# A change to a kernel

A Trainium2 kernel in raw Bass. Each change is traced through the code before it is run; then its result is given, and at the end why.

## The inputs

The reference program's inputs, by name, type and shape:

~~~text
x: float32 [64, 256, 256]
ctx_1024: float32 [64, 77, 256]
g_xattn: float32 [1]
g_ffn: float32 [1]
L0_xattn_Wq: float32 [256, 256]
L0_xattn_Wkv: float32 [256, 512]
L0_xattn_Wfc: float32 [256, 256]
L0_xattn_fc_b: float32 [256]
L0_xattn_qn_w: float32 [64]
L0_xattn_kn_w: float32 [64]
L0_ffn_Wr: float32 [8, 256]
L0_ffn_We: float32 [8, 256, 256]
~~~

## The kernel

This version passes the check below. Parts that the changes do not touch are left out, as marked.

~~~python
from contextlib import ExitStack
import concourse.bass as bass
from concourse import mybir
F32 = mybir.dt.float32
F32R = mybir.dt.float32r
BF16 = mybir.dt.bfloat16
ALU = mybir.AluOpType
ACT = mybir.ActivationFunctionType
AX = mybir.AxisListType
P = 128
B, LQ, D = 64, 256, 256
LK = 77
H, DH = 4, 64
E, TOPK = 8, 2
CAP = int(LQ * TOPK / E * 1.5) + 1
EPS = 1e-5
KC = D // P
BP = 2
PAIRS = B // BP
SUB = LQ // P
T = BP * SUB
TOK = T * P
HK = H * LK
PC = -(-HK // P)
CTX_ROWS = B * LK
BLOCKS = -(-CTX_ROWS // P)
LOAD = 4
# ... lines 28 to 33 stand in the diff
def v_pieces():
    for h in range(H):
        row = h * LK
        while row < (h + 1) * LK:
# ... lines 38 to 41 left out
class Pair:
    def __init__(self, j, c):
        self.n = 2 * j + c
        self.half = j + c // 2
        self.parity = c % 2
class Signal:
    def __init__(self, sem, per_pair, unit=1):
        self.sem, self.per_pair, self.unit = sem, per_pair, unit
    def at(self, pair, k=None):
        return (pair.n * self.per_pair + (self.per_pair if k is None else k)) * self.unit
    def before(self, pair, back=1):
# ... lines 53 to 56 left out
def build(nc, x, ctx_in, g_xattn, g_ffn, Wq, Wkv, Wfc, fc_b, qn_w, kn_w, Wr, We, out):
    es = ExitStack()
    with es:
        def sb(name, shape, dt=F32):
            return es.enter_context(nc.sbuf_tensor(name, shape, dt))
        def bank(name):
            return es.enter_context(nc.psum_tensor(name, [P, 512], F32))
        def sem(name):
            return es.enter_context(nc.semaphore(name))
        def sig(name, per_pair, unit=1):
            return Signal(sem(name), per_pair, unit)
        x_v = x.rearrange("(n b) (q s) d -> n q b (s d)", b=BP, s=SUB)
# ... lines 69 to 77 stand in the diff
        first_weight = sb("first_weight", [P, E])
        minus_half = sb("minus_half", [P, 2 * 8])
        tanh_g = sb("tanh_g", [P, 2])
        bias_bc = sb("bias_bc", [P, D])
        bias_g = sb("bias_g", [P, D])
        qk_w = sb("qk_w", [P, 3])
        stage = sb("stage", [P, 2, E * D])
        stage_r = sb("stage_r", [P, KC, E])
        wq = sb("wq", [P, 2, KC, D], F32R)
        wkv = sb("wkv", [P, 2, KC, 2 * D], F32R)
        wfc = sb("wfc", [P, 2, KC, D], F32R)
        wr = sb("wr", [P, KC, 2, E], F32R)
        we = sb("we", [P, 2, KC, E * D], F32R)
        x_sb = sb("x_sb", [P, 2, T, D])
        ctx_sb = sb("ctx_sb", [P, CTX_HELD, D])
# ... lines 93 to 97 left out
        xn1 = sb("xn1", [P, T, D])
# ... lines 99 to 104 stand in the diff
        k_ve = sb("k_ve", [P, 2, H])
        k_r = sb("k_r", [P, 2, H])
        kn = k_sq
        kT_sb = sb("kT_sb", [P, 3, KC, P])
        kd = sb("kd", [P, BP, KC, 2, LK])
        v_nat = sb("v_nat", [P, V_HELD, 2, D], F32R)
# ... lines 111 to 151 left out
        y = ctx_sb[:, T:2 * T]
        bkA, bkB, bkC, bkD, bkE, bkF = (bank(f"bk{c}") for c in "ABCDEF")
        bkM = [bank("bkM0"), bank("bkM1")]
        lgT_ps = bkC[0:2 * E, :]
        lg_ps = bkC[:, 0:T * 2 * E].rearrange("p (t a e) -> p t a e", a=2, e=E)
# ... lines 157 to 165 stand in the diff
        x2T_bank = [bkF, bkC]
        ROUTE_HALF, GAP_STEP, ROUTE_STEPS = 7, 9, 14
        w_in = sem("w_in")
        stage_in = [sem(f"stage_in{n}") for n in range(6)]
        stage_used = sem("stage_used")
        const_ready = sem("const_ready")
        tanh_ready = sem("tanh_ready")
        hi_ready = sem("hi_ready")
        setup_v = sem("setup_v")
# ... lines 175 to 180 stand in the diff
        rstd1_done = sig("rstd1_done", 1)
# ... lines 182 to 187 left out
        cT_ps, cT_hi, cT_lo = sem("cT_ps"), sem("cT_hi"), sem("cT_lo")
        kv_ps = sem("kv_ps")
        k_sq_done, k_ss_done, k_ve_done, k_r_done = sem("k_sq_done"), sem("k_ss_done"), sem("k_ve_done"), sem("k_r_done")
        kn_done = sem("kn_done")
        v_hi, v_lo = sem("v_hi"), sem("v_lo")
        kT_ps, kT_copied = sem("kT_ps"), sem("kT_copied")
        v_stored = [sem(f"v_stored{i}") for i in range(V_HELD)]
        kT_stored = [sem(f"kT_stored{i}") for i in range(K_HELD)]
# ... lines 196 to 214 left out
        pT_lo = sig("pT_lo", T)
# ... lines 216 to 245 left out
        weights = [
            (chunked(stage[:, 0, KC * D:3 * KC * D], 2 * D), Wkv.rearrange("(k p) f -> p k f", p=P), None, wkv),
            (chunked(stage[:, 0, 0:KC * D], D), Wq.rearrange("(k p) f -> p k f", p=P), None, wq),
            (chunked(stage[:, 0, 3 * KC * D:4 * KC * D], D), Wfc.rearrange("(k p) f -> p k f", p=P),
             tanh_g[:, 0:1], wfc),
            (stage_r[:], Wr.rearrange("e (k p) -> p k e", p=P), None,
# ... lines 252 to 254 left out
        FRONT_WEIGHTS = 4
        UNGATED = 2
        STAGE0_USERS = 3
        SLOTS = T * E // 2
        def block_rows(c):
# ... lines 260 to 269 stand in the diff
            return o_bank[b][:].rearrange("p (m q) -> p m q", m=KC)
# ... lines 271 to 274 left out
        def product(out, pairs):
            terms = [(l[a], r[b]) for l, r in pairs for a, b in SPLIT_TERMS]
            for i, (l, r) in enumerate(terms):
                mm = nc.tensor.matmul(out, l, r, start=(i == 0), stop=(i == len(terms) - 1))
            return mm
        ZEROS, BIAS_G, SETUP_V = 3, 4, 5
# ... lines 281 to 295 left out
        def _(sp):
            def load(pair):
                for used in (xb_done, xn1_done):
                    sp.wait_ge(used.sem, used.before(pair, 2))
                    sp.sem_inc(waits_alone, 1)
                sp.dma_start(x_sb[:, pair.parity].rearrange("p (b s) d -> p b (s d)", b=BP),
                             x_v[pair.n]).then_inc(x_in[pair.parity], 16)
            def load_weights(ns):
                for n in ns:
                    view, src = weights[n][0:2]
                    if n == len(weights) - 1:
                        sp.wait_ge(stage_used, STAGE0_USERS)
                    if src.shape[-1] == E:
                        with nc.allow_non_contiguous_dma("router weights, once"):
                            for k in range(KC):
                                sp.dma_start(view[:, k], src[:, k]).then_inc(stage_in[n], 16)
                    else:
                        sp.dma_start(view, src).then_inc(stage_in[n], 16)
            def load_ctx(g):
# ... lines 315 to 331 stand in the diff
                                 (bias_bc[:], fc_b.partition_broadcast(P)),
                                 (qk_w[0:DH, 0:1], qn_w.rearrange("(d o) -> d o", o=1)),
                                 (qk_w[DH:P, 0:1], qn_w.rearrange("(d o) -> d o", o=1)),
# ... lines 335 to 376 stand in the diff
                    h = slice(j * DH, (j + 1) * DH)
                    for m in range(KC):
                        sp.dma_start(kd[h, :, m, j], kT_of[f.n][h, :, m]).then_inc(kd_in.sem, 16)
            def put_v(f):
                sp.wait_ge(o_ps.sem, o_ps.before(f))
                sp.sem_inc(waits_alone, 1)
                for block, row, k, n, h in V_PIECES:
                    for a in range(2):
                        sp.dma_start(vf[row:row + n, a * BP:(a + 1) * BP, block, (h % 2) * DH:(h % 2 + 1) * DH].bitcast(F32),
                                     v_of[f.n][k:k + n, a, :, h * DH:(h + 1) * DH]).then_inc(v_put.sem, 16)
            def store(pair, b):
                for t in range(b * SUB, (b + 1) * SUB):
                    sp.wait_ge(y_done[t].sem, y_done[t].at(pair))
                    sp.sem_inc(waits_alone, 1)
                sp.dma_start(out_v[pair.n][:, b], y[:, b * SUB:(b + 1) * SUB].rearrange("p s d -> p (s d)")
                             ).then_inc(y_out[b].sem, 16)
# ... lines 393 to 411 stand in the diff
        @block.gpsimd
        def _(pool):
            pool.memset(ident[:], 0.0).then_inc(const_ready, 1)
# ... lines 415 to 428 left out
            def ln1(f):
                pool.wait_ge(var1_done.sem, var1_done.at(f))
                pool.wait_ge(xn1_done.sem, xn1_done.before(f))
                pow_m_half(rstd1[:], ve1[:], T, P).then_inc(rstd1_done.sem, 1)
            def make_xb(f, t):
                pool.wait_ge(setup_v, BIAS_G)
                pool.wait_ge(x1_done.sem, x1_done.before(f))
                nc.gpsimd.tensor_tensor(xb[:, t], x_sb[:, f.parity, t], bias_g[:], ALU.add
                                        ).then_inc(xb_done.sem, 1)
# ... lines 438 to 441 left out
            def k_rsqrt(c):
                rows, at = block_rows(c), c % 2
                pool.wait_ge(k_ss_done, c + 1)
                nc.gpsimd.tensor_scalar(k_ve[0:rows, at], k_ss[0:rows, at], 1.0 / DH, EPS, ALU.mult, ALU.add
                                        ).then_inc(k_ve_done, 1)
                pool.wait_ge(k_ve_done, c + 1)
# ... lines 448 to 458 stand in the diff
                pow_m_half(q_r[:].rearrange("p t h -> p (t h)")[:, half], q_ve[:, half], SUB * H, P
                           ).then_inc(q_r_done.sem, 1)
            def normalise(f, t):
                pool.wait_ge(p_inv_done.sem, p_inv_done.at(f, t + 1))
                pr = probs[:, t, 0:HK].rearrange("p (h k) -> p h k", k=LK)
                nc.gpsimd.tensor_tensor(pr, pr, p_inv[:, t].unsqueeze(2).to_broadcast([P, H, LK]), ALU.mult
                                        ).then_inc(probs_done.sem, 1)
# ... lines 466 to 480 left out
            def slots(m, p, f):
                if f:
                    ln1(f)
                if m:
# ... lines 485 to 490 stand in the diff
                    make_xb(f, 0)
                    q_rsqrt(f, 0)
                    q_rsqrt(f, 1)
                    make_xb(f, 1)
# ... lines 495 to 497 left out
                    normalise(f, 1)
                    normalise(f, 2)
                    normalise(f, 3)
                if m:
# ... lines 502 to 519 stand in the diff
                for t in range(T):
                    normalise(f, t)
            def fill():
                first_round(Pair(0, 0), Pair(0, 1))
# ... lines 524 to 528 left out
        def _(act):
            def gates():
                act.wait_ge(w_in, 16 * 7)
                nc.scalar.activation(tanh_g[:], tanh_g[:], ACT.Tanh).then_inc(tanh_ready, 1)
                act.wait_ge(tanh_ready, 1)
            def weights_hi(ns):
                for n in ns:
                    view, src, scale, w = weights[n]
                    act.wait_ge(stage_in[n], 16 * (KC if src.shape[-1] == E else 1))
                    if scale is None:
                        nc.scalar.activation(w[:, 0], view, ACT.Copy).then_inc(hi_ready, 1)
                    else:
                        nc.scalar.activation(w[:, 0], view, ACT.Copy, scale=scale).then_inc(hi_ready, 1)
            def copy(dst, src, **kw):
                return nc.scalar.activation(dst, src, ACT.Copy, **kw)
            def ln1(f):
                act.wait_ge(shift1_done.sem, shift1_done.at(f))
                act.wait_ge(xT_ps.sem, xT_ps.before(f))
                act.wait_ge(qT_ps.sem, qT_ps.before(f))
                for t in range(T):
                    nc.scalar.activation(xn1[:, t], x_sb[:, f.parity, t], ACT.Identity,
                                         scale=rstd1[:, t:t + 1], bias=shift1[:, t:t + 1]
                                         ).then_inc(xn1_done.sem, 1)
            def ln2(p):
                act.wait_ge(shift2_done.sem, shift2_done.at(p))
                act.wait_ge(x2T_ps.sem, x2T_ps.before(p))
                for t in range(T):
                    nc.scalar.activation(xn2[:, t], x1[:, p.parity, t], ACT.Identity,
                                         scale=rstd2[:, t:t + 1], bias=shift2[:, t:t + 1]
                                         ).then_inc(xn2_done.sem, 1)
            def ctx_hi(c):
                rows, at = block_rows(c), c % 2
                act.wait_ge(cT_ps, c + 1)
# ... lines 562 to 577 stand in the diff
                act.wait_ge(kT_ps, c + 1)
# ... lines 579 to 610 stand in the diff
                copy(xT[:, 0, k], front_bank(f, k)[:]).then_inc(xT_hi.sem, 1)
# ... lines 612 to 653 left out
            def experts(m, c):
# ... lines 655 to 658 left out
                for i in range(2):
                    e = 2 * (c % (E // 2)) + i
                    ins = nc.scalar.activation(a_out[:, t % 2, (e // 4) * 2 + i],
                                               bkM[1][:, i * D:(i + 1) * D], ACT.Copy,
                                               scale=gate[:, m.parity, t, e:e + 1])
                ins.then_inc(a_ready.sem, 1)
            def chunk(k, m, p):
                pair, c = chunk_of(k, m, p)
                if pair:
                    experts(pair, c)
            def slot(k, m, p, f):
# ... lines 670 to 679 stand in the diff
                        xT_part(f, 0)
# ... lines 681 to 692 left out
                        q_part(f, 0)
# ... lines 694 to 699 stand in the diff
                        q_part(f, 1)
# ... lines 701 to 725 left out
                if k == 15:
                    chunk(k, m, p)
# ... lines 728 to 743 stand in the diff
                xT_part(g, 1)
# ... lines 745 to 754 stand in the diff
                exps(f, 0)
# ... lines 756 to 772 left out
        def _(dve):
# ... lines 774 to 776 left out
            def gated_constants():
                dve.wait_ge(tanh_ready, 1)
                nc.vector.tensor_scalar(bias_g[:], bias_bc[:], tanh_g[:, 0:1], None, ALU.mult
                                        ).then_inc(setup_v, 1)
                nc.vector.scalar_tensor_tensor(out=qk_w[:, 2:3], in0=qk_w[:, 0:1], scalar=float(DH) ** -0.5,
                                               in1=qk_w[:, 1:2], op0=ALU.mult, op1=ALU.mult
                                               ).then_inc(setup_v, 1)
            def weights_lo(ns):
                for n in ns:
                    view, _, scale, w = weights[n]
                    dve.wait_ge(hi_ready, n + 1)
                    if scale is None:
                        nc.vector.tensor_tensor(w[:, 1], view, w[:, 0].bitcast(F32), ALU.subtract
                                                ).then_inc(stage_used, 1)
                    else:
                        nc.vector.scalar_tensor_tensor(out=w[:, 1], in0=view, scalar=scale,
# ... lines 793 to 799 stand in the diff
                                               op0=ALU.mult, op1=ALU.subtract).then_inc(stage_used, 1)
            def lo(dst, src, hi):
                return nc.vector.tensor_tensor(dst, src, hi.bitcast(F32), ALU.subtract)
            def layernorm_stats(pair, src, stats, mv, ve, stats_done, var_done, tiles):
                for t in tiles:
                    nc.vector.bn_stats(stats[:, t], src[:, t]).then_inc(stats_done.sem, 1)
                for t in tiles:
                    dve.wait_ge(stats_done.sem, stats_done.at(pair, t + 1))
                    dve.sem_inc(waits_alone, 1)
                    nc.vector.bn_aggr(mv[:, t], stats[:, t]).then_inc(var_done.sem, 1)
                if tiles[-1] == T - 1:
                    dve.wait_ge(var_done.sem, var_done.at(pair, T))
                    nc.vector.tensor_scalar(ve[:], mv[:, :, 1], EPS, None, ALU.add).then_inc(var_done.sem, 1)
            def ln1(f):
                dve.wait_ge(x_in[f.parity], 16 * f.half + 16)
                dve.wait_ge(xn1_done.sem, xn1_done.before(f))
                layernorm_stats(f, x_sb[:, f.parity], stats1, mv1, ve1, stats1_done, var1_done, range(T))
# ... lines 817 to 819 left out
            def ln1_shift(f):
                dve.wait_ge(rstd1_done.sem, rstd1_done.at(f))
                shift(mv1, rstd1, shift1[:]).then_inc(shift1_done.sem, 1)
            def ln2_shift(p):
                dve.wait_ge(rstd2_done.sem, rstd2_done.at(p))
                shift(mv2, rstd2, shift2[:]).then_inc(shift2_done.sem, 1)
# ... lines 826 to 837 left out
            def ctx_lo(c):
# ... lines 839 to 845 stand in the diff
                dve.wait_ge(k_sq_done, c + 1)
                if c > 1:
                    dve.wait_ge(k_ve_done, c - 1)
                nc.vector.tensor_reduce(k_ss[0:rows, c % 2], k_sq[0:rows, c % 3].rearrange("k (h d) -> k h d", d=DH),
# ... lines 850 to 882 stand in the diff
            def q_sums(f, i):
# ... lines 884 to 904 left out
            def inverse(f, t):
                dve.wait_ge(exp_done.sem, exp_done.at(f, t + 1))
                nc.vector.reciprocal(p_inv[:, t], p_sum[:, t]).then_inc(p_inv_done.sem, 1)
# ... lines 908 to 999 left out
            def chunk(k, m, p):
                pair, c = chunk_of(k, m, p)
                if pair:
                    experts(pair, c)
            def slot(k, m, p, f):
                if k == 0:
                    if p:
                        o_part(p, 1)
# ... lines 1008 to 1013 stand in the diff
                    if f:
                        ln1_shift(f)
# ... lines 1016 to 1028 stand in the diff
                        q_mean(f, 0)
                    chunk(k, m, p)
# ... lines 1031 to 1064 left out
                if k == 14:
# ... lines 1066 to 1071 left out
                    chunk(k, m, p)
# ... lines 1073 to 1094 stand in the diff
                xT_part(g, 1)
# ... lines 1096 to 1111 stand in the diff
                route(p, 0)
                inverse(f, 1)
                route(p, 1)
                inverse(f, 2)
# ... lines 1116 to 1130 left out
        def _(pe):
            pe.wait_ge(const_ready, 4 + E + 3)
            def moe(m, c):
# ... lines 1134 to 1142 left out
                product(bkM[c % 2][:], [
                    ([lhs[:, a, k, t * P:(t + 1) * P] for a in range(2)],
                     [we[:, a, k, ep * 512:(ep + 1) * 512] for a in range(2)]) for k in range(KC)]).then_inc(moe_ps.sem, 1)
            def fc(p, i):
                pe.wait_ge(o_lo.sem, o_lo.at(p, i + 1))
                for t in range(2 * i, 2 * i + 2):
                    mm = product(fc_bank[i][:, (t % 2) * D:(t % 2 + 1) * D], [
                        ([oT[:, a, m, t * P:(t + 1) * P] for a in range(2)],
# ... lines 1151 to 1197 stand in the diff
                    pe.wait_ge(x1_done.sem, x1_done.before(f))
                for k in range(KC):
                    for t in range(T):
                        tr = pe.transpose(front_bank(f, k)[:, t * P:(t + 1) * P], xn1[:, t, k * P:(k + 1) * P],
                                          ident[:])
                    tr.then_inc(xT_ps.sem, 1)
# ... lines 1204 to 1210 left out
            def q_transpose(f, i):
                pe.wait_ge(q_nat_done.sem, q_nat_done.at(f, i + 1))
                pe.wait_ge(q_sq_done.sem, q_sq_done.at(f, i + 1))
                for m in range(KC):
                    for j in range(SUB):
                        tr = pe.transpose(qT_half(f, i)[:, m, j * P:(j + 1) * P],
# ... lines 1217 to 1222 stand in the diff
                    mm = pe.matmul(s_bank[t][:, m * 2 * LK:(m + 1) * 2 * LK], qT[:, m, t * P:(t + 1) * P],
                                   kd[:, t // SUB, m].rearrange("p j k -> p (j k)"), start=True, stop=True)
                mm.then_inc(s_ps.sem, 1)
            def p_transpose(f, t):
                pe.wait_ge(probs_done.sem, probs_done.at(f, t + 1))
                for c in range(PC):
                    tr = pe.transpose(s_bank[t][:, c * P:(c + 1) * P], probs[:, t, c * P:(c + 1) * P], ident[:])
                tr.then_inc(pT_ps.sem, 1)
            def attend(f, m, b, p):
                if m == 0:
                    pe.wait_ge(v_put.sem, v_put.at(f))
                    pe.wait_ge(pT_lo.sem, pT_lo.at(f, SUB * (b + 1)))
# ... lines 1235 to 1258 left out
            def logits_transpose(p):
                pe.wait_ge(lgT_copied.sem, lgT_copied.at(p))
                pe.sem_inc(waits_alone, 1)
                for t in range(T):
                    tr = pe.transpose(lg_ps[:, t].rearrange("p a e -> p (a e)"), lgT[:, t * P:(t + 1) * P],
                                      ident[0:2 * E, 0:2 * E])
                tr.then_inc(lg_done.sem, 1)
            def positions(p):
# ... lines 1267 to 1269 left out
                pe.matmul(pos_ps[:, 0:BP * E], before[:], mk[:, 1], start=False, stop=True)
                pe.matmul(pos_ps[:, BP * E:], upto[:], mk[:, 0], start=True, stop=False)
                pe.matmul(pos_ps[:, BP * E:], before[:], mk[:, 1], start=False, stop=True).then_inc(pos_done.sem, 1)
            def slot(k, m, p, f):
# ... lines 1274 to 1282 stand in the diff
                    if f:
                        q(f, 0)
                    if p:
# ... lines 1286 to 1291 stand in the diff
                    if f:
# ... lines 1293 to 1315 left out
                    attend(f, 1, 0, p)
# ... lines 1317 to 1353 stand in the diff
                scores(f, 0)
# ... lines 1355 to 1389 left out
~~~

## The check

Each version is built for the chip and then run in the instruction-level simulator with its race detector on. The run must end, and the outputs must be finite and agree with the reference within bounds. A version can fail by a data race, a semaphore race, a deadlock, NaN or inf, wrong values, a read of memory that it has not written, or a refusal by the build. The simulator fills memory that was never written with NaN and refuses most reads of bytes that still belong to an earlier tile.

## Change 1, to the kernel above

~~~diff
--- before.py
+++ after.py
@@ -28,6 +28,7 @@
 V_HELD = 3
 K_HELD = 3
 CTX_HELD = 2 * LOAD
+FILL_BLOCKS = 13
 SPLIT_TERMS = ((0, 0), (0, 1), (1, 0))
 BIG = 3.0e38
 V_BLOCKS = ((0, 0), (1, 0), (1, 1), (2, 1))
@@ -69,9 +70,9 @@
         out_v = out.rearrange("(n b) (q s) d -> n q b (s d)", b=BP, s=SUB)
         ctx_rows = ctx_in.rearrange("b k d -> (b k) d")
         kT_d = nc.dram_tensor("kT_rows", (P, KC, CTX_ROWS), F32, kind="Internal").ap()
-        v_d = nc.dram_tensor("v_rows", (2, CTX_ROWS, D), F32, kind="Internal").ap()
+        v_d = nc.dram_tensor("v_rows", (CTX_ROWS, 2, D), F32, kind="Internal").ap()
         kT_of = kT_d.rearrange("p m (n b k) -> n p b m k", b=BP, k=LK)
-        v_of = v_d.rearrange("a (n b k) d -> n k a b d", b=BP, k=LK)
+        v_of = v_d.rearrange("(n b k) a d -> n k a b d", b=BP, k=LK)
         ident = sb("ident", [P, P])
         before = sb("before", [P, P], BF16)
         upto = sb("upto", [P, P], BF16)
@@ -99,6 +100,7 @@
         q_nat = xn1
         xb = sb("xb", [P, T, D])
         xT = sb("xT", [P, 2, KC, TOK], F32R)
+        ctx_late = sb("ctx_late", [P, 2, D])
         cT = sb("cT", [P, 2, 2, KC, P], F32R)
         k_sq = sb("k_sq", [P, 3, D])
         k_ss = sb("k_ss", [P, 2, H])
@@ -157,9 +159,7 @@
         pos_ps = bkC[:, T * 2 * E:T * 3 * E]
         front_banks = [bkA, bkB]
         front_banks_in_fill = [bkM[0], bkM[1]]
-        cT_bank = [bkA, bkB]
-        kT_bank = [bkF, bkC]
-        kv_bank = [bkD, bkE, bkM[0], bkM[1]]
+        kv_banks_in_fill = [bkD, bkE, bkM[0], bkM[1]]
         s_bank = [bkA, bkB, bkD, bkE]
         o_bank = [bkF, bkC]
         fc_bank = [bkA, bkB]
@@ -175,6 +175,7 @@
         waits_alone = sem("waits_alone")
         x_in = [sem("x_in0"), sem("x_in1")]
         ctx_in_sem = [sem("ctx_in0"), sem("ctx_in1")]
+        ctx_late_in = [sem("ctx_late_in0"), sem("ctx_late_in1")]
         y_out = [sig("y_out0", 1, 16), sig("y_out1", 1, 16)]
         stats1_done = sig("stats1_done", 4)
         var1_done = sig("var1_done", 5)
@@ -260,10 +261,33 @@
             return min(P, CTX_ROWS - c * P)
         def stored(c, held):
             return 16 * (c // held + 1)
-        HI_AT = {3: 1, 5: 2, 7: 3}
-        EXPERT_HI_AT = {10 + i: divmod(i, E // 2) for i in range(KC * (E // 2))}
-        LAST_WEIGHT_LOAD = 8
-        LN1_STATS, LN1_SHIFT, LN1_ROWS = 1, 3, 4
+        def in_fill(c):
+            return c < FILL_BLOCKS
+        def cT_psum(c):
+            bank = ((bkF, bkC)[c % 2] if in_fill(c) else bkE)
+            return bank[:, 0:KC * P].rearrange("p (k r) -> p k r", k=KC)
+        def kT_psum(c):
+            bank = kv_bank(c) if in_fill(c) else bkE
+            return bank[:, 0:KC * P].rearrange("p (m r) -> p m r", m=KC)
+        def kv_bank_of(c):
+            if not in_fill(c):
+                return 0
+            return 2 + c % 2 if c >= TWO_BANKS else c % 4
+        def kv_bank(c):
+            return kv_banks_in_fill[kv_bank_of(c)]
+        def kv_bank_user_before(c):
+            same = [b for b in range(c) if kv_bank_of(b) == kv_bank_of(c)]
+            return same[-1] if same else None
+        def ctx_rows_of(c):
+            return ctx_sb[:, c % CTX_HELD] if in_fill(c) else ctx_late[:, c % 2]
+        def block_of(f):
+            c = FILL_BLOCKS - 1 + f.n
+            return c if 1 <= f.n and c < BLOCKS else None
+        def last_block(f):
+            return ((f.n + 1) * BP * LK - 1) // P
+        TWO_BANKS, SCORE_BLOCK = 8, 10
+        HI_AT = {1: 1, 6: 2, 7: 3}
+        LN1_STATS, LN1_SHIFT, LN1_ROWS = 1, 2, 2
         def p_chunks(t):
             return s_bank[t][:, 0:PC * P].rearrange("p (c q) -> p c q", c=PC)
         def o_half(b):
@@ -315,17 +339,20 @@
                 if g > 1:
                     sp.wait_ge(cT_ps, (g - 1) * LOAD)
                     sp.sem_inc(waits_alone, 1)
-                n = min(LOAD, CTX_ROWS // P - g * LOAD)
+                n = min(LOAD, FILL_BLOCKS - g * LOAD)
                 at = g * LOAD % CTX_HELD
                 first_row = g * LOAD * P
                 sp.dma_start(ctx_sb[:, at:at + n],
                              ctx_rows[first_row:first_row + n * P].rearrange("(j p) d -> p j d", p=P)
                              ).then_inc(ctx_in_sem[g % 2], 16)
-                if (g + 1) * LOAD > CTX_ROWS // P and CTX_ROWS % P:
-                    sp.dma_start(ctx_sb[0:CTX_ROWS % P, at + n], ctx_rows[CTX_ROWS // P * P:]
-                                 ).then_inc(ctx_in_sem[g % 2], 16)
+            def load_late(c):
+                sp.wait_ge(cT_ps, c - 1)
+                sp.sem_inc(waits_alone, 1)
+                rows = block_rows(c)
+                sp.dma_start(ctx_late[0:rows, c % 2], ctx_rows[c * P:c * P + rows]).then_inc(ctx_late_in[c % 2], 16)
             load_weights([0])
             load_ctx(0)
+            load(Pair(0, 0))
             with nc.allow_non_contiguous_dma("small one-time loads"):
                 for dst, src in ((tanh_g[:, 0:1], g_xattn.partition_broadcast(P)),
                                  (tanh_g[:, 1:2], g_ffn.partition_broadcast(P)),
@@ -335,42 +362,30 @@
                                  (qk_w[0:DH, 1:2], kn_w.rearrange("(d o) -> d o", o=1)),
                                  (qk_w[DH:P, 1:2], kn_w.rearrange("(d o) -> d o", o=1))):
                     sp.dma_start(dst, src).then_inc(w_in, 16)
+            load_weights([1])
             load_ctx(1)
-            load(Pair(0, 0))
-            load_weights(range(1, FRONT_WEIGHTS + 1))
+            load_weights(range(UNGATED, FRONT_WEIGHTS))
             load(Pair(0, 1))
+            load_weights([FRONT_WEIGHTS])
             def store_v(c):
                 rows, at = block_rows(c), c % V_HELD
                 sp.wait_ge(v_lo, c + 1)
                 sp.sem_inc(waits_alone, 1)
-                for a in range(2):
-                    sp.dma_start(v_d[a, c * P:c * P + rows], v_nat[0:rows, at, a].bitcast(F32)
-                                 ).then_inc(v_stored[at], 16)
+                sp.dma_start(v_d[c * P:c * P + rows], v_nat[0:rows, at].bitcast(F32)).then_inc(v_stored[at], 16)
             def store_kT(c):
                 rows, at = block_rows(c), c % K_HELD
                 sp.wait_ge(kT_copied, c + 1)
                 sp.sem_inc(waits_alone, 1)
                 sp.dma_start(kT_d[:, :, c * P:c * P + rows], kT_sb[:, at, :, 0:rows]).then_inc(kT_stored[at], 16)
-            def all_stored():
-                sp.wait_ge(setup_v, ZEROS)
-                sp.sem_inc(waits_alone, 1)
-                for c in range(BLOCKS - V_HELD, BLOCKS):
-                    sp.wait_ge(v_stored[c % V_HELD], 2 * stored(c, V_HELD))
-                    sp.sem_inc(waits_alone, 1)
-                for c in range(BLOCKS - K_HELD, BLOCKS):
-                    sp.wait_ge(kT_stored[c % K_HELD], stored(c, K_HELD))
-                    sp.sem_inc(waits_alone, 1)
-            def contexts():
-                for i in range(BLOCKS + 2):
-                    if i < BLOCKS:
-                        store_v(i)
-                    if i >= 2:
-                        store_kT(i - 2)
-                    if i % LOAD == 0 and (i // LOAD + 2) * LOAD < BLOCKS:
-                        load_ctx(i // LOAD + 2)
-                    if i == LAST_WEIGHT_LOAD:
-                        load_weights([len(weights) - 1])
+            def stored_until(last):
+                for c in range(last - 2, last + 1):
+                    if c >= 0:
+                        sp.wait_ge(kT_stored[c % K_HELD], stored(c, K_HELD))
+                        sp.sem_inc(waits_alone, 1)
+                        sp.wait_ge(v_stored[c % V_HELD], stored(c, V_HELD))
+                        sp.sem_inc(waits_alone, 1)
             def put_k(f):
+                stored_until(last_block(f))
                 sp.wait_ge(s_ps.sem, s_ps.before(f))
                 sp.sem_inc(waits_alone, 1)
                 for j in range(2):
@@ -393,19 +408,38 @@
             def step(m, p, f, ahead):
                 if ahead:
                     load(ahead)
+                    if block_of(ahead):
+                        load_late(block_of(ahead))
                 if f:
                     put_k(f)
                     put_v(f)
                 store(m, 0)
+                if f and block_of(f):
+                    store_v(block_of(f))
+                    store_kT(block_of(f))
                 store(m, 1)
             def fill():
-                contexts()
-                all_stored()
-                put_k(Pair(0, 0))
-                put_v(Pair(0, 0))
+                for i in range(FILL_BLOCKS + 2):
+                    if i < FILL_BLOCKS:
+                        store_v(i)
+                    if i >= 2:
+                        store_kT(i - 2)
+                    if i % LOAD == 0 and (i // LOAD + 2) * LOAD < FILL_BLOCKS:
+                        load_ctx(i // LOAD + 2)
+                    if i == 6:
+                        sp.wait_ge(setup_v, ZEROS)
+                        sp.sem_inc(waits_alone, 1)
+                        put_k(Pair(0, 0))
+                        put_v(Pair(0, 0))
+                    if i == 9:
+                        load_weights([len(weights) - 1])
+                        load_late(block_of(Pair(0, 1)))
+                load_late(block_of(Pair(0, 2)))
                 load(Pair(0, 2))
                 put_k(Pair(0, 1))
                 put_v(Pair(0, 1))
+                store_v(block_of(Pair(0, 1)))
+                store_kT(block_of(Pair(0, 1)))
             pipeline(sp, fill, step)
             for b in range(BP):
                 sp.wait_ge(y_out[b].sem, 16 * PAIRS)
@@ -448,11 +482,6 @@
                 if c > 1:
                     pool.wait_ge(kn_done, c - 1)
                 pow_m_half(k_r[0:rows, at], k_ve[0:rows, at], H, rows).then_inc(k_r_done, 1)
-            def contexts():
-                for c in range(BLOCKS):
-                    k_rsqrt(c)
-                    if c == LN1_STATS:
-                        ln1(Pair(0, 0))
             def q_rsqrt(f, i):
                 pool.wait_ge(q_ve_done.sem, q_ve_done.at(f, i + 1))
                 half = slice(i * SUB * H, (i + 1) * SUB * H)
@@ -485,6 +514,8 @@
                     finish_tile(m, 0)
                 if p:
                     ln2(p)
+                if f and block_of(f):
+                    k_rsqrt(block_of(f))
                 if m:
                     finish_tile(m, 1)
                 if f:
@@ -502,18 +533,28 @@
                     finish_tile(m, 2)
                     finish_tile(m, 3)
             def first_round(f, g):
-                contexts()
-                make_xb(f, 0)
+                k_rsqrt(0)
+                k_rsqrt(1)
+                ln1(f)
+                k_rsqrt(2)
+                k_rsqrt(3)
+                q_rsqrt(f, 0)
+                k_rsqrt(4)
+                q_rsqrt(f, 1)
+                for c in range(5, SCORE_BLOCK):
+                    k_rsqrt(c)
                 ln1(g)
-                q_rsqrt(f, 0)
-                q_rsqrt(f, 1)
-                for t in (1, 3, 2):
+                for t in range(T):
+                    if SCORE_BLOCK + t < FILL_BLOCKS:
+                        k_rsqrt(SCORE_BLOCK + t)
+                    normalise(f, t)
+                for t in range(T):
                     make_xb(f, t)
-                for t in range(T):
-                    normalise(f, t)
             def second_round(p, f):
                 ln2(p)
                 q_rsqrt(f, 0)
+                if block_of(f):
+                    k_rsqrt(block_of(f))
                 q_rsqrt(f, 1)
                 for t in range(T):
                     make_xb(f, t)
@@ -562,16 +603,16 @@
                 if c > 1:
                     act.wait_ge(kv_ps, c - 1)
                 copy(cT[:, at, 0, :, 0:rows],
-                     cT_bank[at][:, 0:KC * P].rearrange("p (k r) -> p k r", k=KC)[:, :, 0:rows]).then_inc(cT_hi, 1)
+                     cT_psum(c)[:, :, 0:rows]).then_inc(cT_hi, 1)
             def kv(c):
                 rows = block_rows(c)
-                bank = kv_bank[c % 4][0:rows]
+                bank = kv_bank(c)[0:rows]
                 act.wait_ge(kv_ps, c + 1)
                 if c > 2:
                     act.wait_ge(kT_ps, c - 2)
                 nc.scalar.activation(k_sq[0:rows, c % 3], bank[:, 0:D], ACT.Square).then_inc(k_sq_done, 1)
                 if c >= V_HELD:
-                    act.wait_ge(v_stored[c % V_HELD], 2 * stored(c - V_HELD, V_HELD))
+                    act.wait_ge(v_stored[c % V_HELD], stored(c - V_HELD, V_HELD))
                 copy(v_nat[0:rows, c % V_HELD, 0], bank[:, D:2 * D]).then_inc(v_hi, 1)
             def kT_part(c):
                 rows = block_rows(c)
@@ -579,32 +620,20 @@
                 if c >= K_HELD:
                     act.wait_ge(kT_stored[c % K_HELD], stored(c - K_HELD, K_HELD))
                 copy(kT_sb[:, c % K_HELD, :, 0:rows],
-                     kT_bank[c % 2][:, 0:KC * P].rearrange("p (m r) -> p m r", m=KC)[:, :, 0:rows],
+                     kT_psum(c)[:, :, 0:rows],
                      scale=qk_w[:, 2:3]).then_inc(kT_copied, 1)
-            def expert_hi(k, ep):
-                act.wait_ge(stage_in[FRONT_WEIGHTS + k], 16)
-                pair = slice(ep * 2 * D, (ep + 1) * 2 * D)
-                nc.scalar.activation(we[:, 0, k, pair], stage[:, 1 - k, pair], ACT.Copy, scale=tanh_g[:, 1:2]
-                                     ).then_inc(hi_ready, 1)
-            def contexts():
-                ctx_hi(0)
-                weights_hi([0])
-                gates()
-                for i in range(BLOCKS + 2):
-                    if i + 1 < BLOCKS:
+            def contexts(blocks):
+                for i in blocks:
+                    if i + 1 < FILL_BLOCKS:
                         ctx_hi(i + 1)
-                    if i < BLOCKS:
-                        kv(i)
                     if i == 2:
                         act.wait_ge(setup_v, SETUP_V)
                     if i >= 2:
                         kT_part(i - 2)
+                    if i < FILL_BLOCKS:
+                        kv(i)
                     if i in HI_AT:
                         weights_hi([HI_AT[i]])
-                    if i in EXPERT_HI_AT:
-                        expert_hi(*EXPERT_HI_AT[i])
-                    if i == LN1_ROWS:
-                        ln1(Pair(0, 0))
             def xT_part(f, k):
                 act.wait_ge(xT_ps.sem, xT_ps.at(f, k + 1))
                 act.wait_ge(q_ps.sem, q_ps.before(f))
@@ -670,10 +699,14 @@
                 if k == 0 and p:
                     o_part(p, 1)
                 if k == 1:
+                    if f and block_of(f):
+                        ctx_hi(block_of(f))
                     chunk(k, m, p)
                 if k == 3:
                     if f:
                         ln1(f)
+                        if block_of(f):
+                            kv(block_of(f))
                     chunk(k, m, p)
                 if k == 4:
                     if f:
@@ -694,6 +727,8 @@
                 if k == 7:
                     if f:
                         q(f, 1)
+                        if block_of(f):
+                            kT_part(block_of(f))
                     chunk(k, m, p)
                 if k == 8:
                     if f:
@@ -728,16 +763,27 @@
                     if f:
                         o_part(f, 0)
             def first_round(f, g):
-                contexts()
+                ctx_hi(0)
+                weights_hi([0])
+                gates()
+                contexts(range(0, 2))
+                ln1(f)
+                contexts(range(2, 3))
                 xT_part(f, 0)
                 xT_part(f, 1)
+                contexts(range(3, 4))
                 q(f, 0)
+                contexts(range(4, 5))
                 q(f, 1)
                 q_part(f, 0)
+                contexts(range(5, 6))
                 q_part(f, 1)
+                contexts(range(6, SCORE_BLOCK))
                 ln1(g)
                 for t in range(T):
                     exps(f, t)
+                    contexts(range(SCORE_BLOCK + t, SCORE_BLOCK + t + 1))
+                contexts(range(SCORE_BLOCK + T, FILL_BLOCKS + 2))
                 for t in range(T):
                     pT_part(f, t)
                 xT_part(g, 0)
@@ -745,10 +791,17 @@
                 o_part(f, 0)
             def second_round(p, f):
                 o_part(p, 1)
+                if block_of(f):
+                    ctx_hi(block_of(f))
                 q(f, 0)
+                if block_of(f):
+                    kv(block_of(f))
+                weights_hi([FRONT_WEIGHTS, FRONT_WEIGHTS + 1])
                 q(f, 1)
                 q_part(f, 0)
                 ln2(p)
+                if block_of(f):
+                    kT_part(block_of(f))
                 q_part(f, 1)
                 x2T_part(p, 0)
                 x2T_part(p, 1)
@@ -793,7 +846,7 @@
                                                        in1=w[:, 0].bitcast(F32), op0=ALU.mult,
                                                        op1=ALU.subtract).then_inc(stage_used, 1)
             def expert_lo(k, ep):
-                dve.wait_ge(hi_ready, FRONT_WEIGHTS + k * (E // 2) + ep + 1)
+                dve.wait_ge(hi_ready, FRONT_WEIGHTS + k + 1)
                 pair = slice(ep * 2 * D, (ep + 1) * 2 * D)
                 nc.vector.scalar_tensor_tensor(out=we[:, 1, k, pair], in0=stage[:, 1 - k, pair],
                                                scalar=tanh_g[:, 1:2], in1=we[:, 0, k, pair].bitcast(F32),
@@ -839,7 +892,7 @@
                 rows, at = block_rows(c), c % 2
                 dve.wait_ge(cT_hi, c + 1)
                 lo(cT[:, at, 1, :, 0:rows],
-                   cT_bank[at][:, 0:KC * P].rearrange("p (k r) -> p k r", k=KC)[:, :, 0:rows], cT[:, at, 0, :, 0:rows]
+                   cT_psum(c)[:, :, 0:rows], cT[:, at, 0, :, 0:rows]
                    ).then_inc(cT_lo, 1)
             def kv(c):
                 rows = block_rows(c)
@@ -850,33 +903,24 @@
                                         AX.X, ALU.add).then_inc(k_ss_done, 1)
                 dve.wait_ge(v_hi, c + 1)
                 v = v_nat[0:rows, c % V_HELD]
-                lo(v[:, 1], kv_bank[c % 4][0:rows, D:2 * D], v[:, 0]).then_inc(v_lo, 1)
+                lo(v[:, 1], kv_bank(c)[0:rows, D:2 * D], v[:, 0]).then_inc(v_lo, 1)
             def k_scale(c):
                 rows = block_rows(c)
                 dve.wait_ge(k_r_done, c + 1)
                 nc.vector.tensor_tensor(
                     kn[0:rows, c % 3].rearrange("k (h d) -> k h d", d=DH),
-                    kv_bank[c % 4][0:rows, 0:D].rearrange("k (h d) -> k h d", d=DH),
+                    kv_bank(c)[0:rows, 0:D].rearrange("k (h d) -> k h d", d=DH),
                     k_r[0:rows, c % 2].unsqueeze(2).to_broadcast([rows, H, DH]), ALU.mult).then_inc(kn_done, 1)
-            def contexts():
-                weights_lo([0])
-                ctx_lo(0)
-                gated_constants()
-                for i in range(BLOCKS + 1):
-                    if i + 1 < BLOCKS:
+            def contexts(blocks):
+                for i in blocks:
+                    if i + 1 < FILL_BLOCKS:
                         ctx_lo(i + 1)
-                    if i >= 1:
+                    if 1 <= i < FILL_BLOCKS + 1:
                         k_scale(i - 1)
-                    if i < BLOCKS:
+                    if i < FILL_BLOCKS:
                         kv(i)
-                    if i - 1 in HI_AT:
-                        weights_lo([HI_AT[i - 1]])
-                    if i - 1 in EXPERT_HI_AT:
-                        expert_lo(*EXPERT_HI_AT[i - 1])
-                    if i == LN1_STATS:
-                        ln1(Pair(0, 0))
-                    if i == LN1_SHIFT:
-                        ln1_shift(Pair(0, 0))
+                    if i in HI_AT:
+                        weights_lo([HI_AT[i]])
             def xT_part(f, k):
                 dve.wait_ge(xT_hi.sem, xT_hi.at(f, k + 1))
                 lo(xT[:, 1, k], front_bank(f, k)[:], xT[:, 0, k]).then_inc(xT_lo.sem, 1)
@@ -1008,6 +1052,8 @@
                     chunk(k, m, p)
                     if f:
                         ln1(f)
+                if k == 1 and f and block_of(f):
+                    ctx_lo(block_of(f))
                 if k == 2:
                     if p:
                         residual(p, 0)
@@ -1016,13 +1062,18 @@
                     if p:
                         residual(p, 1)
                     chunk(k, m, p)
-                if k == 3 and p:
-                    ln2_shift(p)
+                if k == 3:
+                    if p:
+                        ln2_shift(p)
+                    if f and block_of(f):
+                        kv(block_of(f))
                 if k == 4:
                     if f:
                         xT_part(f, 0)
                         xT_part(f, 1)
                     chunk(k, m, p)
+                if k == 5 and f and block_of(f):
+                    k_scale(block_of(f))
                 if k == 6:
                     if f:
                         q_sums(f, 0)
@@ -1073,22 +1124,32 @@
                     if f:
                         o_part(f, 0)
             def first_round(f, g):
-                contexts()
+                weights_lo([0])
+                ctx_lo(0)
+                gated_constants()
+                contexts(range(0, 2))
+                ln1(f)
+                contexts(range(2, 3))
+                ln1_shift(f)
                 xT_part(f, 0)
                 xT_part(f, 1)
+                contexts(range(3, 4))
                 q_sums(f, 0)
                 q_mean(f, 0)
-                ln1(g)
+                contexts(range(4, 5))
                 q_sums(f, 1)
                 q_mean(f, 1)
+                contexts(range(5, SCORE_BLOCK))
+                ln1(g)
+                row_max(f, 0)
                 ln1_shift(g)
-                row_max(f, 0)
-                row_max(f, 1)
-                row_max(f, 2)
-                inverse(f, 0)
-                row_max(f, 3)
+                contexts(range(SCORE_BLOCK, SCORE_BLOCK + 1))
                 for t in range(1, T):
-                    inverse(f, t)
+                    row_max(f, t)
+                    contexts(range(SCORE_BLOCK + t, SCORE_BLOCK + t + 1))
+                    inverse(f, t - 1)
+                contexts(range(SCORE_BLOCK + T, FILL_BLOCKS + 1))
+                inverse(f, T - 1)
                 for t in range(T):
                     pT_part(f, t)
                 xT_part(g, 0)
@@ -1096,16 +1157,28 @@
                 o_part(f, 0)
             def second_round(p, f):
                 o_part(p, 1)
+                if block_of(f):
+                    ctx_lo(block_of(f))
                 q_sums(f, 0)
                 q_mean(f, 0)
+                if block_of(f):
+                    kv(block_of(f))
                 residual(p, 0)
                 residual(p, 1)
+                if block_of(f):
+                    k_scale(block_of(f))
                 q_sums(f, 1)
                 q_mean(f, 1)
                 ln2_shift(p)
-                row_max(f, 0)
+                for ep in range(E // 2):
+                    expert_lo(0, ep)
+                expert_lo(1, 0)
+                expert_lo(1, 1)
                 x2T_part(p, 0)
                 x2T_part(p, 1)
+                row_max(f, 0)
+                expert_lo(1, 2)
+                expert_lo(1, 3)
                 for t in range(1, T):
                     row_max(f, t)
                 inverse(f, 0)
@@ -1151,47 +1224,44 @@
                          [wfc[:, a, m] for a in range(2)]) for m in range(KC)])
                 mm.then_inc(fc_ps.sem, 1)
             def ctx_transpose(c):
-                rows, at = block_rows(c), c % 2
-                g = c // LOAD
-                if c % LOAD == 0:
-                    last = (g + 1) * LOAD > CTX_ROWS // P
-                    pe.wait_ge(ctx_in_sem[g % 2], 16 * (g // 2 + 1 + (1 if last and CTX_ROWS % P else 0)))
-                if c > 1:
-                    pe.wait_ge(cT_lo, c - 1)
+                rows = block_rows(c)
+                if in_fill(c):
+                    if c % LOAD == 0:
+                        pe.wait_ge(ctx_in_sem[c // LOAD % 2], 16 * (c // LOAD // 2 + 1))
+                    if c > 1:
+                        pe.wait_ge(cT_lo, c - 1)
+                else:
+                    pe.wait_ge(ctx_late_in[c % 2], 16 * ((c - FILL_BLOCKS) // 2 + 1))
+                    pe.wait_ge(pT_lo.sem, pT_lo.at(Pair(0, c - FILL_BLOCKS)))
                 for k in range(KC):
-                    tr = pe.transpose(cT_bank[at][:, k * P:k * P + rows], ctx_sb[0:rows, c % CTX_HELD, k * P:(k + 1) * P],
+                    tr = pe.transpose(cT_psum(c)[:, k, 0:rows], ctx_rows_of(c)[0:rows, k * P:(k + 1) * P],
                                       ident[0:rows, 0:rows])
                 tr.then_inc(cT_ps, 1)
             def kv(c):
                 rows, at = block_rows(c), c % 2
                 pe.wait_ge(cT_lo, c + 1)
-                if c > 3:
-                    pe.wait_ge(kn_done, c - 3)
-                    pe.wait_ge(v_lo, c - 3)
-                product(kv_bank[c % 4][0:rows, :], [
+                other = kv_bank_user_before(c)
+                if other is not None:
+                    pe.wait_ge(kT_copied, other + 1)
+                product(kv_bank(c)[0:rows, :], [
                     ([cT[:, at, a, k, 0:rows] for a in range(2)],
                      [wkv[:, a, k] for a in range(2)]) for k in range(KC)]).then_inc(kv_ps, 1)
             def k_transpose(c):
                 rows = block_rows(c)
                 pe.wait_ge(kn_done, c + 1)
-                if c > 1:
-                    pe.wait_ge(kT_copied, c - 1)
+                pe.wait_ge(v_lo, c + 1)
                 for m in range(KC):
-                    tr = pe.transpose(kT_bank[c % 2][:, m * P:m * P + rows], kn[0:rows, c % 3, m * P:(m + 1) * P],
+                    tr = pe.transpose(kT_psum(c)[:, m, 0:rows], kn[0:rows, c % 3, m * P:(m + 1) * P],
                                       ident[0:rows, 0:rows])
                 tr.then_inc(kT_ps, 1)
-            def contexts():
-                for _ in range(17):
-                    pe.matmul(bkF[:, 0:P], ident[:], ident[:], start=True, stop=True)
-                ctx_transpose(0)
-                pe.wait_ge(stage_used, 1)
-                for i in range(BLOCKS + 2):
-                    if i + 1 < BLOCKS:
+            def contexts(blocks):
+                for i in blocks:
+                    if i + 1 < FILL_BLOCKS:
                         ctx_transpose(i + 1)
-                    if i < BLOCKS:
+                    if 2 <= i < FILL_BLOCKS + 2:
+                        k_transpose(i - 2)
+                    if i < FILL_BLOCKS:
                         kv(i)
-                    if i >= 2:
-                        k_transpose(i - 2)
             def x_transpose(f):
                 pe.wait_ge(xn1_done.sem, xn1_done.at(f))
                 if f.n != 1:
@@ -1217,6 +1287,10 @@
                                           q_nat[:, 2 * i + j, m * P:(m + 1) * P], ident[:])
                 tr.then_inc(qT_ps.sem, 1)
             def scores(f, t):
+                if t == 2 and block_of(f):
+                    pe.wait_ge(v_lo, block_of(f) + 1)
+                if t == 3 and block_of(f):
+                    pe.wait_ge(kT_copied, block_of(f) + 1)
                 pe.wait_ge(kd_in.sem, kd_in.at(f))
                 pe.wait_ge(qT_done.sem, qT_done.at(f, 1 if t == 0 else SUB))
                 for m in range(KC):
@@ -1274,9 +1348,13 @@
                 pair, c = chunk_of(k, m, p)
                 if pair:
                     moe(pair, c)
+                if k == 0 and f and block_of(f):
+                    ctx_transpose(block_of(f))
                 if k == 1 and p:
                     fc(p, 0)
                     fc(p, 1)
+                if k == 2 and f and block_of(f):
+                    kv(block_of(f))
                 if k == 3 and f:
                     x_transpose(f)
                 if k == 5:
@@ -1286,6 +1364,8 @@
                         x2_transpose(p, 0)
                         x2_transpose(p, 1)
                 if k == 6 and f:
+                    if block_of(f):
+                        k_transpose(block_of(f))
                     q_transpose(f, 0)
                     q(f, 1)
                 if k == 7:
@@ -1317,37 +1397,47 @@
                 if k == 15 and f:
                     attend(f, 0, 1, p)
                     attend(f, 1, 1, p)
-            def keep_busy(n):
-                for _ in range(n):
-                    pe.matmul(bkF[:], wkv[:, 0, 0, 0:P], wkv[:, 0, 0], start=True, stop=True)
             def first_round(f, g):
-                contexts()
+                for _ in range(17):
+                    pe.matmul(bkA[:, 0:P], ident[:], ident[:], start=True, stop=True)
+                ctx_transpose(0)
+                pe.wait_ge(stage_used, 1)
+                contexts(range(0, 3))
+                x_transpose(f)
+                contexts(range(3, 4))
                 pe.wait_ge(stage_used, UNGATED)
-                pe.wait_ge(setup_v, ZEROS)
-                x_transpose(f)
                 q(f, 0)
+                contexts(range(4, 5))
                 q(f, 1)
                 q_transpose(f, 0)
+                contexts(range(5, 6))
                 q_transpose(f, 1)
-                pe.wait_ge(kT_copied, BLOCKS)
-                keep_busy(6)
-                pe.wait_ge(v_lo, BLOCKS)
+                contexts(range(6, SCORE_BLOCK))
+                pe.wait_ge(kT_copied, TWO_BANKS - 2)
                 for t in range(T):
                     scores(f, t)
+                contexts(range(SCORE_BLOCK, FILL_BLOCKS + 2))
+                pe.wait_ge(kT_copied, FILL_BLOCKS)
                 x_transpose(g)
-                for t in range(T):
-                    keep_busy(3)
+                pe.wait_ge(setup_v, ZEROS)
+                for t in range(T):
                     p_transpose(f, t)
                 for b in range(BP):
                     attend(f, 0, b, None)
                     attend(f, 1, b, None)
+                if block_of(g):
+                    ctx_transpose(block_of(g))
             def second_round(p, f):
                 q(f, 0)
+                if block_of(f):
+                    kv(block_of(f))
                 pe.wait_ge(stage_used, FRONT_WEIGHTS)
                 fc(p, 0)
                 fc(p, 1)
                 q(f, 1)
                 q_transpose(f, 0)
+                if block_of(f):
+                    k_transpose(block_of(f))
                 q_transpose(f, 1)
                 x2_transpose(p, 0)
                 x2_transpose(p, 1)
~~~

### Trace

1. Hunks in order.
 - Constants: FILL_BLOCKS = 13. DRAM `v_rows` becomes (row, a, d).
 - Tiles: new `ctx_late` [P,2,256] F32, 2 KiB per partition.
 - Banks: cT moves to bkF/bkC in the fill. kv uses bkD, bkE, bkM0, bkM1 by c % 4, then bkM0/bkM1 from c = 8. kT shares its kv bank. Late blocks use bkE (cT, kT) and bkD (kv).
 - Semaphores: new `ctx_late_in[2]`.
 - Helpers: `block_of`, `last_block`, `stored_until`, HI_AT = {1,6,7}, SCORE_BLOCK = 10.
 - SP: load order, one v store per block, `put_k` waits for stored blocks, late loads in `step`.
 - Pool: `contexts` is gone; `k_rsqrt` is interleaved with ln1, q_rsqrt and normalise.
 - ACT: `contexts(blocks)` does ctx_hi, kT_part, kv; ln1 is called from `first_round`; expert weights go hi in the second round.
 - DVE: `contexts(blocks)` does ctx_lo, k_scale, kv; ln1 and ln1_shift are called from `first_round`.
 - PE: `contexts(blocks)` is split around x_transpose, q and scores; v_lo is waited for in k_transpose.

2. Ranges. CTX_ROWS = 64·77 = 4928, BLOCKS = 39. `block_of` gives 13 for n = 1, 14 for n = 2 and 38 for n = 26, then None. `last_block` gives 1, 2, 3 for n = 0, 1, 2; 32 for n = 26; 38 for n = 31. Every pair reads blocks already stored on SP's path, and 154 rows touch at most three blocks, which `range(last - 2, last + 1)` covers.

3. v store. The new rearrange "(n b k) a d -> n k a b d" keeps the index order that `put_v` uses. One DMA per block replaces two, and ACT's wait changes from `2 * stored(...)` to `stored(...)`: 16 per use. Store c+3 can be issued only after ACT has seen store c complete, so increments of two DMAs on one semaphore do not mix.

4. Fill context loads. At i = 0, 8 < 13 issues load_ctx(2). At i = 4, 12 < 13 issues load_ctx(3) with n = 1 after cT_ps ≥ 8. At i = 8 nothing is issued. PE's wait for block 12 is ctx_in_sem[1] ≥ 32, from groups 1 and 3. The counts agree.

5. kv bank sharing. Does kT overwrite k or v while either is being read? k_transpose waits `kn_done, c + 1` and `v_lo, c + 1`. DVE's v_lo follows v_hi, and its k_ss waits for k_sq_done, so all readers have finished. Reuse: block 8 has other = 6 and needs kT_copied ≥ 7. PE issues k_transpose(6) before kv(8) in i = 8, and ACT does kT_part(6) before kv(8). That ordering holds. The Trainium skill's PSUM page asks for guarding by bank rather than address, and these waits cover the whole bank.

6. Scores in the fill use bkD and bkE. Their last kv users are blocks 4 and 5, and `kT_copied, TWO_BANKS - 2` is 6, which covers both. x_transpose(g) waits kT_copied ≥ 13; the lines of `front_bank` are left out.

7. The start of `first_round`, where three engines interleave ln1 with contexts, by hand.
 ACT: ctx_hi(0) makes cT_hi 1. weights_hi([0]) and gates follow. contexts(range(0, 2)): i = 0 does ctx_hi(1) and kv(0); i = 1 does ctx_hi(2), kv(1), weights_hi([1]). cT_hi is now 3. Next is `ln1(f)`, whose first line is `act.wait_ge(shift1_done.sem, shift1_done.at(f))`. For n = 0, `at` is a full pair's count, above zero. Only afterwards comes `contexts(range(2, 3))`, whose first instruction group is ctx_hi(3).

8. DVE over the same stretch: weights_lo([0]), ctx_lo(0), gated_constants. contexts(range(0, 2)): i = 0 does ctx_lo(1), kv(0); i = 1 does ctx_lo(2), k_scale(0), kv(1), weights_lo([1]). Then ln1(f) makes the statistics. Next is `contexts(range(2, 3))`: i = 2, and `if i + 1 < FILL_BLOCKS: ctx_lo(i + 1)` calls ctx_lo(3). Its wait is `dve.wait_ge(cT_hi, c + 1)`, so cT_hi ≥ 4. `ln1_shift(f)` stands after this call.

9. Question: can either wait be met by something else? shift1_done is incremented in DVE's `shift(mv1, rstd1, shift1[:]).then_inc(shift1_done.sem, 1)` in ln1_shift, which is behind ctx_lo(3). The fourth cT_hi increment comes from ACT's ctx_hi(3), which is behind ln1(f). No other printed line increments either. Each engine runs one instruction stream, and the skill's architecture page describes it as having its own program counter, with PSUM's page calling the ACT and DVE queues strict FIFO. A later ctx_hi(3) cannot pass the blocked xn1 rows.

10. Does the old code have the same shape? There DVE did ln1_shift at the end of i = 3, after ctx_lo(4), and ACT did ln1 at the end of i = 4, after ctx_hi(5). ACT was two blocks ahead. The new split puts ACT's ln1 after i = 1, with ctx_hi(2) as its last, while DVE's shift comes after i = 2 and needs ctx_hi(3). The lead is gone.

11. Do the other engines reach this point first without a fault? Pool: k_rsqrt(0) and k_rsqrt(1) need k_ss of blocks 0 and 1, both produced; ln1(f) then gives rstd1. PE: ctx_transpose(0..3) needs cT_lo ≥ 2 for block 3, produced; kv(2) needs cT_lo ≥ 3, produced. PE then waits for xn1_done. SP's store_v(2) waits v_lo ≥ 3, which DVE's kv(2) never delivers. All engines stop there.

12. Remaining places. The late block's ctx_transpose waits pT_lo of pair n−1, which frees bkD and bkE. kv(13) waits kT_copied ≥ 5 (other = 4). scores t = 2 and t = 3 wait for v_lo and kT_copied. ctx_late_in[1] is 16 for block 13 and 32 for block 15. expert_lo waits hi_ready ≥ 5 and 6, matching one hi per k; the tuples of weights 4 and 5 are left out. None of these is reached.

13. Weighing. The cycle is certain on every schedule: ACT ln1 (shift1_done) → DVE ln1_shift, behind ctx_lo(3) (cT_hi ≥ 4) → ACT ctx_hi(3), behind ln1. It comes in the first blocks, before any output. No earlier race was found on the printed lines. The forecast is a deadlock.

Verdict before the run: it deadlocks (chance of passing: 3 in 100).

### Result

The version deadlocked.

~~~text
DeadlockException: Deadlock detected!
simulate(): machine quiescent with 8 timeline(s) still parked — deadlock:
  Core 0: ACT waits for DVE, DVE waits for ACT.
  Core 0: ACT is stuck at I-4752 (EventSemaphore, just before kernel.py:590): shift1_done (Sem124) is 0 and must be >= 1. DVE I-9318 (TensorScalarPtr, kernel.py:871) would add 1, but comes 5 instructions after I-9309, where DVE is stuck; 31 more instructions would add to it.
  Core 0: DVE is stuck at I-9309 (TensorTensor, kernel.py:855): cT_hi (Sem131) is 3 and must be >= 4. ACT I-4759 (Activation, kernel.py:584) would add 1, but comes 6 instructions after I-4752, where ACT is stuck; 35 more instructions would add to it.
  Core 0: SP is stuck at I-87 (EventSemaphore, just before kernel.py:374): v_lo (Sem140) is 2 and must be >= 3. DVE I-9316 (TensorTensor, kernel.py:855) would add 1, but comes 4 instructions after I-9309, where DVE is stuck; 36 more instructions would add to it.
  Core 0: PE is stuck at I-16579 (EventSemaphore, just before kernel.py:1271): xn1_done (Sem125) is 0 and must be >= 4. ACT I-4753 (Activation, kernel.py:590) would add 1, but comes 1 instruction after I-4752, where ACT is stuck; 127 more instructions would add to it.
  Core 0: PL is stuck at I-1923 (TensorScalarPtr, kernel.py:479): k_ss_done (Sem135) is 2 and must be >= 3. DVE I-9314 (TensorReduce, kernel.py:902) would add 1, but comes 3 instructions after I-9309, where DVE is stuck; 36 more instructions would add to it.
~~~

## Trying a fix

Steps 7 to 9 found this cycle: shift1_done 0 of 1 on ACT, cT_hi 3 of 4 on DVE. ACT's new `ln1(f)` before `contexts(range(2, 3))` is the fault. Moving it behind matches DVE's shift and `LN1_SHIFT, LN1_ROWS = 2, 2`; moving DVE's shift would also serve.

~~~diff
--- before.py
+++ after.py
@@ -768,6 +768,6 @@
                 gates()
                 contexts(range(0, 2))
+                contexts(range(2, 3))
                 ln1(f)
-                contexts(range(2, 3))
                 xT_part(f, 0)
                 xT_part(f, 1)
~~~

ctx_hi(3) now precedes the wait for shift1_done. ACT's i = 2 needs kT_ps 1 and kv_ps 3, which PE gives before x_transpose(f), so DVE reaches ln1_shift(f). Counts do not change. The later interleaving of row_max, exps, normalise and k_rsqrt also runs through by hand. The remaining risk is a race or bank clash that the deadlock hid, on left-out bank assignments of q and front_bank. Chance of passing: 84 in 100.

The patched version passed the check.

The run confirms that moving ACT's `contexts(range(2, 3))` ahead of `ln1(f)` cures the fault in the simulator; the patched version was not run on a chip. The rest of the change stays. The `xn1` rows of the first pair now stand behind one more block on ACT. Putting DVE's `ln1_shift(f)` ahead of its `contexts(range(2, 3))` was not tried. The try's walk through `row_max` and `exps` rested on bodies that are left out, so only the run bears it out. The quoted constants read in full `LN1_STATS, LN1_SHIFT, LN1_ROWS = 1, 2, 2`.

## Why change 1 failed

The deciding rule comes from the code, with the Trainium skill's PSUM page on strict FIFO queues: neither engine can reach its later increment past a blocked wait. The kernel before the change was protected because ACT issued `ctx_hi(5)` before its `ln1`, while DVE needed only `ctx_lo(4)` before the shift.

A chip would hang too, since the same streams hold the same unsatisfiable waits; not run there.

The trace in hindsight. Steps 7 to 9 decided it. Step 11's stops for PE and SP also agree with the message. It names no wait for Pool, which the message shows parked on `k_ss_done` at 2 against 3, in `k_rsqrt(2)` after its `ln1`.

Step 10 is false in "ACT was two blocks ahead". Before its `ln1`, ACT had issued `ctx_hi(5)`, and DVE needed `ctx_lo(4)` before the shift, so the lead was one block. The change turned one ahead into one behind.

Steps 6 and 12 rested partly on left-out lines, `front_bank` and the last two weight entries. The failing run never reached those places. The patched version keeps that code and ran to the end, which settles them for the simulator only.

To carry over. When a per-block loop shared by two engines is split around another stage, list for each engine the last block index issued before that stage. Where the producer waits in that stage for the consumer's signal, its index must be at least the one the consumer needs before it gives that signal.
